# A change to a kernel

A Trainium2 kernel in raw Bass. Each change is traced through the code before it is run; then its result is given, and at the end why.

## The inputs

From the reference program:

~~~python
kernel_name = 'mk_prb_d1_jaxref_r4_a6d52a'
~~~

The reference program's inputs, by name, type and shape:

~~~text
L0_attn_x: float32 [1, 4096, 256]
L0_attn_Wq: float32 [256, 256]
L0_attn_bq: float32 [256]
L0_attn_Wk: float32 [256, 256]
L0_attn_bk: float32 [256]
L0_attn_Wv: float32 [256, 256]
L0_attn_bv: float32 [256]
L0_attn_Wo: float32 [256, 256]
L0_attn_bo: float32 [256]
L0_attn_gamma: float32 [256]
L0_attn_beta: float32 [256]
L0_attn_W1: float32 [256, 1024]
L0_attn_b1: float32 [1024]
L0_attn_W2: float32 [1024, 256]
L0_attn_b2: float32 [256]
L0_ffn_gate_w: float32 [8, 256]
L0_ffn_gate_b: float32 [8]
L0_ffn_up_w: float32 [8, 816, 256]
L0_ffn_up_b: float32 [8, 816]
L0_ffn_gp_w: float32 [8, 816, 256]
L0_ffn_gp_b: float32 [8, 816]
L0_ffn_down_w: float32 [8, 256, 816]
L0_ffn_down_b: float32 [8, 256]
~~~

## The kernel

This version passes the check below. Parts that the changes do not touch are left out, as marked.

~~~python
import concourse.bass as bass
from concourse import mybir
from collections import namedtuple
from contextlib import ExitStack
import numpy as np
F32, F32R = mybir.dt.float32, mybir.dt.float32r
I32, U32 = mybir.dt.int32, mybir.dt.uint32
ALU, ACT, AX = mybir.AluOpType, mybir.ActivationFunctionType, mybir.AxisListType
ds = bass.ds
P = 128
S, D, H, DH, WIN = 4096, 256, 8, 32, 64
KC = D // P
F1 = 4 * D
FC1 = F1 // P
E, F = 8, 816
NT = S // P
GT = 4
FILLS = 6
GN = GT * P
NG = S // GN
WT = GT + 1
WN = WT * P
# ... lines 23 to 25 left out
BT = 2 * P
NF = 2 * S // BT
NS = (2 * S + E * (P - 1)) // P - 2 * NF
NB = NF + NS
SLOTS = NF * BT + NS * P
NE = 26
SMALLS = [*range(NE + 1, NB, 2), NB - 1]
WHOLES = [b for b in range(NB) if b not in SMALLS]
ROW_OF = {b: n * BT for n, b in enumerate(WHOLES)} | {b: NF * BT + n * P for n, b in enumerate(SMALLS)}
assert len(SMALLS) == NS and WHOLES[0:NE + 1] == [*range(NE + 1)]
REC = D + 2
FCH = 7
FR = F - (FCH - 1) * P
GRW = WIN + FR
# ... lines 40 to 46 stand in the diff
BIW = 2 * FCH
EPS = 1e-5
SCALE = float(DH) ** -0.5
FAR = 1e30
C_ID, C_TRI, C_ONE, C_REV, C_TOK, C_BLK = 0, P, 2 * P, 3 * P, 3 * P + E, 3 * P + E + NT
C_EPS = C_BLK + NB
# ... lines 53 to 56 left out
def constants():
# ... lines 58 to 66 left out
    c[:, C_REV:C_REV + E] = E - np.arange(E)
    c[:, C_TOK:C_TOK + NT] = np.arange(P)[:, None] + P * np.arange(NT)[None, :]
    for part in (WHOLES, SMALLS):
# ... lines 70 to 73 left out
V = [f"V{j}" for j in range(WT)]
# ... lines 75 to 80 left out
SEGMENTS = dict(lead=LEAD, first=FIRST, mid=TURN, last=LAST, tail=TAIL)
assert all(len(uses) % 2 == 0 for uses in SEGMENTS.values())
Turn = namedtuple("Turn", "seg g f")
LEADING, OPENING, CLOSING, TRAILING = Turn("lead", 0, 0), Turn("first", 0, 0), Turn("last", NG - 1, NG - 2), Turn("tail", NG, NG - 1)
def uses_before(turn, count):
# ... lines 86 to 88 left out
    if turn.seg == "first":
        return lead
    if turn.seg == "tail":
# ... lines 92 to 101 left out
def turned_rows(turn, n):
    return 1 - n, t_count(1 - n, turn.g * GT + GT, 1 if turn.seg == "last" else 2, turn)
# ... lines 104 to 109 left out
def program(nc, x, wq, wk, wv, wo, w1, w2, gate, rows, cols, gu_rec, dw_rec, bi_rec, const, out):
    xt_dram = nc.dram_tensor("xt_dram", (KC, P, PADROWS), F32, kind="Internal").ap().rearrange("k p s -> p k s")
    xs_dram = nc.dram_tensor("xs_dram", (SLOTS, REC), F32, kind="Internal").ap()
    with ExitStack() as ctx:
        def sems(names):
            return [ctx.enter_context(nc.semaphore(n)) for n in names.split()]
        def phase():
            stack = ExitStack()
            def tile(name, shape, dtype=F32):
                return stack.enter_context(nc.sbuf_tensor(name, [P, *shape] if isinstance(shape, list) else shape, dtype))
# ... lines 120 to 122 left out
        whole, tile = phase()
        ctx.enter_context(whole)
# ... lines 125 to 127 left out
        blk_e = tile("blk_e", (1, 2 * NB), I32)
        dense, tile = phase()
        wq_s, wk_s, wv_s = (tile(n, [2, KC, D], F32R) for n in ("wq_s", "wk_s", "wv_s"))
        xwin = tile("xwin", [KC, WN])
        xw_h, xw_l = (tile(n, [KC, WN], F32R) for n in ("xw_h", "xw_l"))
        k = tile("k", [KC, WN])
# ... lines 134 to 140 left out
        gb_b = tile("gb_b", [E])
# ... lines 142 to 149 left out
        v = tile("v", [WT, H, DH])
# ... lines 151 to 153 left out
        first, tile = phase()
# ... lines 155 to 162 left out
        rt = [tile(f"rt{n}", [NT, E]) for n in range(12)]
        r1 = [tile(f"r1_{n}", [NT]) for n in range(10)]
        r8 = [tile(f"r8_{n}", [E]) for n in range(18)]
        r8i = [tile(f"r8i_{n}", [E], I32) for n in range(3)]
        rb, fold = tile("rb", [NB, E]), tile("fold", [NT, E])
        rbs, new = tile("rbs", [NB]), tile("new", [NB])
        xg_b = tile("xg_b", [GH, GT, D])
        first.close()
# ... lines 171 to 178 left out
        x2t_h, x2t_l = (tile(n, [KC, GN], F32R) for n in ("x2t_h", "x2t_l"))
        h1 = tile("h1", [2, GN])
        h_h, h_l = (tile(n, [FC1, GN], F32R) for n in ("h_h", "h_l"))
# ... lines 182 to 193 stand in the diff
        xt_h, xt_l = (tile(n, [2, KC, BT], F32R) for n in ("xt_h", "xt_l"))
        ht = tile("ht", [2, 2, FCH, BT], F32R)
        ys = tile("ys", [2, 2, D])
# ... lines 197 to 221 left out
        gu_loaded, dw_loaded, bi_loaded, xr_loaded = (sems(f"{n}_0 {n}_1") for n in ("gu_loaded", "dw_loaded", "bi_loaded", "xr_loaded"))
        gu_hi, gu_hi_act, gu_split, dw_hi, dw_split, dw_split_pool = sems("gu_hi gu_hi_act gu_split dw_hi dw_split dw_split_pool")
        silu_warm, last_split = sems("silu_warm last_split")
        ct_full, ct_hi, ct_split = sems("ct_full ct_hi ct_split")
        gu_full, gs_ready, z_ready, hf_ready, hhi_ready, h_split, pad_high = sems("gu_full gs_ready z_ready hf_ready hhi_ready h_split pad_high")
# ... lines 227 to 231 left out
        DENSE = [(wq, wq_s, KC, D), (wk, wk_s, KC, D), (wv, wv_s, KC, D), (w1, w1_s, KC, F1), (w2, w2_s, FC1, D)]
# ... lines 233 to 260 left out
        def before(b, c):
            n = FCH * b + (c - 2 if 3 <= c < FCH - 1 else c - 3 if c < 3 else 0)
            return None if isinstance(b, int) and n <= 0 else n
        def settle(eng):
            eng.sem_inc(passed[eng.engine])
        def through(b, p, n):
            return (b - p) * (n // 2) + n
        def blocks_of(eng, body):
# ... lines 269 to 271 left out
                body(i * 2 + 2, 0)
                body(i * 2 + 3, 1)
            for b in range(NE - 2, NB):
# ... lines 275 to 288 stand in the diff
            turn(OPENING)
            with eng.Fori(0, NG - 2) as f:
                turn(Turn("mid", f + 1, f))
# ... lines 292 to 294 left out
        def _(sp):
# ... lines 296 to 302 left out
            def load_small():
                sp.wait_ge(gate_zero, 1)
                sp.dma_start(gate_s[:, :, 0:E], gate).then_inc(small_loaded, 16)
                sp.dma_start(gb_b[:, :], rows[4:5, 0:E].to_broadcast([P, E])).then_inc(small_loaded, 16)
# ... lines 307 to 313 left out
            def fill(n):
                tiles = SLOTS // P
                first, last = n * tiles // FILLS, (n + 1) * tiles // FILLS
                sp.dma_start(xs_dram.rearrange("(n p) c -> p n c", p=P)[:, first:last, :],
                             across(zrec[:, :], [P, last - first, REC])).then_inc(xs_filled, 16)
            def load_group(g):
                sp.dma_start(xwin[:, :, :], xt_dram[:, :, ds(g * GN, WN)]).then_inc(win_loaded, 16)
            def store_out(g):
                sp.dma_start(out_g[ds(g, 1)].rearrange("o p t d -> p (o t) d"), xn[:, ds(g * GT, GT), :]).then_inc(out_stored, 16)
            def load_residual(g):
                sp.dma_start(xres[:, :, :], x_g[ds(g, 1)].rearrange("o p t d -> p (o t) d")).then_inc(xres_loaded, 16)
# ... lines 325 to 345 left out
            def load_record(dst, records, b, loaded):
                e = sp.value_load(blk_e[0:1, ds(b, 1)], min_val=0, max_val=E - 1)
                new = sp.value_load(blk_e[0:1, ds(b + NB, 1)], min_val=0, max_val=1)
                sp.dma_start(dst, records[ds(e, 1)].rearrange("o p w -> p (o w)"), cond=new).then_inc(loaded, 16)
            def load_gu(b, p, wait=True):
# ... lines 351 to 361 stand in the diff
                    settle(sp)
                    sp.wait_ge(y_kept, (b - 1) * 2)
                    settle(sp)
                if tiles_of(b) == 2:
                    sp.dma_start(xr[:, p], xs_dram[ds(ROW_OF[b] if isinstance(b, int) else b * BT, BT), :].rearrange("(t p) c -> p t c", p=P)).then_inc(xr_loaded[p], 16)
                else:
                    sp.dma_start(xr[:, p, 0], xs_dram[ds(ROW_OF[b], P), :]).then_inc(xr_loaded[p], 16)
            def load_dw(b, p, wait=True):
                if wait:
                    sp.wait_ge(dw_split, (b - 1) * DV)
                    settle(sp)
                    sp.wait_ge(dw_split_pool, (b - 1) * (FCH - DV))
# ... lines 374 to 382 stand in the diff
                settle(sp)
                load_record(bias[:, p], bi_rec, b, bi_loaded[p])
            def turn(at):
# ... lines 386 to 401 left out
            for b in range(2):
                load_gu(b, b, False)
# ... lines 404 to 411 left out
            b, n = m_use(f"F{FC1 - 1}", CLOSING)
            sp.wait_ge(m_full[b], n + 1)
            load_dw(0, 0, False)
# ... lines 415 to 423 stand in the diff
                load_gu(b, p)
                load_dw(b - 1, 1 - p)
                load_rows_of(b, p)
# ... lines 427 to 430 left out
            for b in range(NE - 1, NB):
                load_block(b, b % 2)
            load_dw(NB - 1, (NB - 1) % 2)
            for p in range(2):
                sp.wait_ge(y_sent[p], sent_by(NB, p))
            sp.wait_ge(out_stored, 16 * NG)
        @block.gpsimd
        def _(pool):
            def load_dense(n):
                src, _, chunks, width = DENSE[n]
# ... lines 441 to 444 left out
                pool.dma_start(raw_dense(n).rearrange("p (c n) -> p c n", c=chunks),
# ... lines 446 to 450 left out
            def split_window(g, cs):
                pool.wait_ge(win_loaded, g * 16)
                settle(pool)
                nc.gpsimd.tensor_copy(xw_h[:, :, cs], xwin[:, :, cs]).then_inc(xw_hi, 1)
                pool.wait_ge(xw_hi, g + 1)
                nc.gpsimd.tensor_tensor(xw_l[:, :, cs], xwin[:, :, cs], xw_h[:, :, cs].bitcast(F32), ALU.subtract).then_inc(xw_split, 1)
            def split_first_window():
# ... lines 458 to 460 left out
                for g, to, of in ((0, slice(WIN, WIN + GN), slice(0, GN)), (1, slice(WIN + GN, WN), slice(0, WIN))):
                    wait_copied(pool, g + 1)
                    for k in range(KC):
                        nc.gpsimd.tensor_copy(xw_h[:, k, to], xt[:, g, k, of]).then_inc(first_hi, 1)
                    pool.wait_ge(first_hi, g * KC + KC)
                    for k in range(KC):
                        ins = nc.gpsimd.tensor_tensor(xw_l[:, k, to], xt[:, g, k, of], xw_h[:, k, to].bitcast(F32), ALU.subtract)
# ... lines 468 to 470 left out
            def split_dense(n):
                _, dst, chunks, width = DENSE[n]
# ... lines 473 to 475 left out
                pieces = [slice(at, at + GN) for at in range(0, chunks * width, GN)]
                for cs in pieces:
                    ins = nc.gpsimd.tensor_copy(hi[:, cs], w[:, cs])
                ins.then_inc(wraw_hi, 1)
                pool.wait_ge(wraw_hi, n + 1)
                for cs in pieces:
                    ins = nc.gpsimd.tensor_tensor(lo[:, cs], w[:, cs], hi[:, cs].bitcast(F32), ALU.subtract)
# ... lines 483 to 498 left out
            def add_bias(g):
                for j in range(GT):
                    nc.gpsimd.tensor_tensor(xb[:, j, :], one(xn[:, ds(g * GT + j, 1), :]), bo_b, ALU.add).then_inc(xb_ready, 1)
            b, n = m_use("V4", LEADING)
            pool.wait_ge(m_full[b], n + 1)
            split_window(1, slice(WIN, WN))
# ... lines 505 to 509 left out
            big = [P, NT, E]
# ... lines 511 to 517 left out
            follow(nc.gpsimd.tensor_tensor(rt[11][:, :, :], src[:, :, :], rt[5][:, :, :], ALU.subtract))
# ... lines 519 to 528 left out
            assert done[0] == ROUTE_SLOTS
            split_dense(4)
            def scatter(g):
                for j in range(GT):
                    t = g * GT + j
                    for k in range(2):
                        nc.gpsimd.tensor_copy(stage[:, k, 0:D], one(xn[:, ds(t, 1), :])).then_inc(staged, 1)
                        nc.gpsimd.tensor_copy(stage[:, k, D:REC], one(meta[:, k, ds(t, 1), :])).then_inc(staged, 1)
                        nc.gpsimd.tensor_copy(sidx[:, k:k + 1], slot[:, k, ds(t, 1)]).then_inc(staged, 1)
# ... lines 538 to 552 left out
            with pool.Fori(0, NG - 2) as g:
# ... lines 554 to 558 left out
                split_window(g + 2, slice(WIN, WN))
# ... lines 560 to 569 left out
            def keep_meta(b, p):
                pool.wait_ge(xr_loaded[p], through(b, p, 16))
# ... lines 572 to 575 left out
            def use_meta(b, p):
                pool.wait_ge(y_kept, b * 2 + 2)
                settle(pool)
                if not isinstance(b, int) or b >= 2:
                    pool.wait_ge(y_sent[p], sent_by(b, p) if isinstance(b, int) else (b - p) * 16)
                    settle(pool)
                n = tiles_of(b)
                nc.gpsimd.tensor_copy(dest[:, 2 * p:2 * p + n], kept[:, 2 * p:2 * p + n]).then_inc(meta_ready, 1)
                nc.gpsimd.tensor_copy(wgt[:, p, 0:n], kept_w[:, p, 0:n]).then_inc(meta_ready, 1)
            def dw_low(b, p, c):
# ... lines 586 to 592 stand in the diff
                    pool.wait_ge(h_split, b * FCH + c)
                    settle(pool)
                pool.wait_ge(hhi_ready, b * FCH + (c + 1))
                n = tiles_of(b) * P
                low = ht[0:m, p, 1, c, 0:n] if c < FCH - 1 else ht[WIN:WIN + m, p, 0, c, 0:n]
                nc.gpsimd.tensor_tensor(low, hf[0:m, ring(c), 0:n], ht[0:m, p, 0, c, 0:n].bitcast(F32), ALU.subtract).then_inc(h_split, 1)
                if c == FCH - 1:
                    pool.wait_ge(h_split, b * FCH + FCH)
            def send(b, p):
                pool.wait_ge(y_ready, b + 1)
                if not isinstance(b, int) or b >= 1:
                    settle(pool)
                    pool.wait_ge(y_sent[1 - p], sent_by(b, 1 - p) if isinstance(b, int) else (b + p) * 16)
                settle(pool)
                for t in range(tiles_of(b)):
                    index = dest[:, 2 * p + t:2 * p + t + 1]
                    nc.gpsimd.indirect_dma_start(out, bass.IndirectOffsetOnAxis(index, 0), ys[:, p, t, :], None,
                                                 bounds_check=S - 1, oob_is_err=False, compute_op=ALU.add).then_inc(y_sent[p], 16)
# ... lines 611 to 618 stand in the diff
                            use_meta(b - 1, 1 - p)
                if isinstance(b, int) and b == 2:
                    pool.wait_ge(out_stored, 16 * NG)
                if not isinstance(b, int) or b >= 2:
# ... lines 623 to 628 left out
            for b in range(NE - 1, NB - 1):
                body(b, b % 2)
            last, side = NB - 1, (NB - 1) % 2
            for c in range(DV, FCH):
                dw_low(last - 1, 1 - side, c)
            keep_meta(last, side)
            use_meta(last - 1, 1 - side)
            send(last - 2, side)
            use_meta(last, side)
            send(last - 1, 1 - side)
            send(last, side)
        @block.scalar
        def _(act):
# ... lines 642 to 649 left out
            def copy_group(g):
# ... lines 651 to 655 left out
                nc.scalar.activation(xt[:, g % GH, 0, :], bank[2 * (g % 2)][:, :], ACT.Copy).then_inc(xt_copied[0], 1)
            def copy_logits(h):
                act.wait_ge(gate_full, h + 1)
                nc.scalar.activation(lt[:, h, :], bank[4 + h][:, :], ACT.Copy).then_inc(lt_copied, 1)
# ... lines 660 to 667 left out
            def v_copy(at, j):
                b, n = m_use(f"V{j}", at)
                bk = full(f"V{j}", at)
                nc.scalar.activation(v[:, j, :, :], bk[:, 0:D].rearrange("p (h d) -> p h d", d=DH), ACT.Copy).then_inc(m_free[b], 1)
            def v_late(at, j):
                b, n = late_value(at, j)
                act.wait_ge(t_full[b], n)
                nc.scalar.activation(v[:, j, :, :], t_bank[b][:, 0:D].rearrange("p (h d) -> p h d", d=DH), ACT.Copy).then_inc(t_free[b], 1)
            def v_front(at):
                b, n = m_use("V1", at)
                act.wait_ge(m_full[b], n + 1)
                nc.scalar.activation(v[:, 0, :, :], v[:, GT, :, :], ACT.Copy).then_inc(v_kept, 1)
# ... lines 680 to 686 left out
            def pt_copy(at, j, r):
                act.wait_ge(t_full[r % 2], t_count(r % 2, at.g * GT + j, r // 2 + 1, at))
                nc.scalar.activation(pt[:, r].rearrange("p a n -> p (a n)"), t_bank[r % 2][:, :], ACT.Copy).then_inc(t_free[r % 2], 1)
            def shares_copy(at, j):
                act.wait_ge(t_full[0], t_count(0, at.g * GT + j, 3, at))
                nc.scalar.activation(shares[:, j % 2, :], t_bank[0][:, 0:D], ACT.Copy).then_inc(t_free[0], 1)
            def x2_hi(at):
                for n in range(2):
                    b, uses = turned_rows(at, n)
                    act.wait_ge(t_full[b], uses)
                    nc.scalar.activation(x2t_h[:, :, n * BT:(n + 1) * BT], t_bank[b][:, :].rearrange("p (k c) -> p k c", k=KC), ACT.Copy).then_inc(m_hi, 1)
            def gelu(at):
                for c in range(FC1):
# ... lines 700 to 705 left out
                    nc.scalar.activation(h_h[:, c, :], h1[:, c % 2, :], ACT.Copy).then_inc(gelu_hi, 1)
# ... lines 707 to 711 left out
            for g in range(NG):
# ... lines 713 to 719 left out
                if g == GH + 1:
# ... lines 721 to 723 left out
                    nc.scalar.activation(nbq[:, :], col[:, 0:KC], ACT.Copy, scale=-SCALE).then_inc(nbq_ready, 1)
# ... lines 725 to 735 left out
            for j in range(2, WT):
                v_copy(LEADING, j)
            def turn(at):
                g, more = at.g, at.seg != "last"
                for j in range(GT):
# ... lines 741 to 746 left out
                    elif more:
                        v_copy(at, 2)
                    pt_copy(at, j, 2)
                    if more and j == 2:
# ... lines 751 to 754 left out
                    if more and j == 2:
# ... lines 756 to 762 left out
                    if more and j == 2:
                        v_front(at)
                        v_copy(at, 1)
                    elif more and j == GT - 1:
# ... lines 767 to 769 left out
                    if at.seg == "first" and j == 1:
# ... lines 771 to 773 left out
                if more:
# ... lines 775 to 781 left out
            def rows_hi(b, p):
                act.wait_ge(ct_full, b + 1)
                n = tiles_of(b) * P
                nc.scalar.activation(xt_h[:, p, :, 0:n], bank[4][:, :].rearrange("p (k c) -> p k c", k=KC)[:, :, 0:n], ACT.Copy).then_inc(ct_hi, 1)
# ... lines 786 to 792 left out
            def silu(b, p, c):
# ... lines 794 to 797 left out
                if c == 0 and (not isinstance(b, int) or b >= 2):
                    act.wait_ge(y_full, b - 1)
                act.wait_ge(hf_ready, b * FCH + (c + 1))
# ... lines 801 to 816 stand in the diff
                for c in range(FCH + 1):
                    if c < FCH:
                        gate_bias(b, p, c)
                    if c >= 1:
                        silu(b, p, c - 1)
                    if c == ROWS_AT and more:
# ... lines 823 to 829 stand in the diff
            for c in range(FCH - GA, FCH):
                gu_high(0, 0, c)
            rows_hi(0, 0)
# ... lines 833 to 835 left out
            dw_high(0, 0)
            wait_dense_done(act)
            for c in range(FCH - GA, FCH):
                gu_high(1, 1, c)
# ... lines 840 to 842 left out
        def _(dve):
# ... lines 844 to 870 left out
            big = [P, NT, E]
            rev = across(cst[:, C_REV:C_REV + E], big)
            logits, one1, one2 = rt[0], rt[2], rt[6]
            def add_gate_bias(h):
                dve.wait_ge(logits_full, h + 1)
                link(nc.vector.tensor_tensor(logits[:, h * NT // 2:(h + 1) * NT // 2, :].rearrange("p (n t) e -> p n t e", t=GT),
                                             bank[4 + h][:, :].rearrange("p (t n c) -> p n t c", t=GT, n=GH)[:, :, :, 0:E],
                                             gb_b[:, :].rearrange("p (a b e) -> p a b e", a=1, b=1).to_broadcast([P, GH, GT, E]), ALU.add))
# ... lines 879 to 886 left out
            def route_second():
                link(nc.vector.scalar_tensor_tensor(rt[3][:, :, :], one1[:, :, :], -3e38, logits[:, :, :], ALU.mult, ALU.add))
                pick(rt[3], r1[2], one2, rt[4], r1[3])
                link(nc.vector.tensor_tensor(rt[7][:, :, :], logits[:, :, :], spread(r1[0][:, :], big), ALU.subtract))
                link(nc.vector.tensor_tensor(r1[5][:, :], r1[2][:, :], r1[0][:, :], ALU.subtract))
                assert steps[0] == ROUTE_EXP
                link(nc.vector.tensor_tensor(rt[9][:, :, :], one1[:, :, :], one2[:, :, :], ALU.add))
                assert steps[0] == ROUTE_PICKS
# ... lines 895 to 905 left out
            def keep_counts(at):
                for n, part in enumerate((rt[3], rt[5])):
                    bk, free = full(f"C{n}", at)
                    nc.vector.tensor_copy(part[:, :, :], bk[:, 0:NT * E].rearrange("p (t e) -> p t e", e=E)).then_inc(free, 1)
# ... lines 910 to 913 left out
            def route_starts():
# ... lines 915 to 918 left out
                halves, pairs = r8[6], r8[0]
                link(nc.vector.tensor_scalar(halves[:, :], r8i[1][:, :], 1.0, None, ALU.mult))
                link(nc.vector.tensor_scalar(pairs[:, :], r8i[2][:, :], 1.0, None, ALU.mult))
                link(nc.vector.tensor_tensor(pairs[:, E - 1:E], halves[:, E - 1:E], pairs[:, E - 1:E], ALU.subtract))
                def summed(src, dsts):
                    for n, dst in enumerate(dsts):
                        ahead = 1 << n
                        link(nc.vector.tensor_tensor(dst[:, ahead:E], src[:, ahead:E], src[:, 0:E - ahead], ALU.add))
# ... lines 927 to 932 left out
                link(nc.vector.tensor_tensor(full[:, 1:E], ends[:, 1:E], ends[:, 0:E - 1], ALU.subtract))
                link(nc.vector.tensor_copy(full[:, 0:1], ends[:, 0:1]))
                single = r8[7]
                link(nc.vector.scalar_tensor_tensor(single[:, :], full[:, :], -2.0, halves[:, :], ALU.mult, ALU.add))
                link(nc.vector.tensor_scalar(single[:, :], single[:, :], 0.0, None, ALU.max))
                singles = summed(single, r8[8:11])
                link(nc.vector.tensor_tensor(r8[11][:, :], singles[:, :], single[:, :], ALU.subtract))
                link(nc.vector.tensor_tensor(r8[12][:, :], ends[:, :], full[:, :], ALU.subtract))
# ... lines 941 to 947 left out
            def route_blocks():
                pairs = slice(NE + 1, NB)
                for at, ends in ((slice(0, NB), r8[3]), (pairs, r8[10]), (slice(NB - 1, NB), r8[10])):
                    count = (at.stop - at.start) // (2 if at is pairs else 1)
                    wide = [P, count, E]
# ... lines 953 to 959 left out
                link(nc.vector.tensor_scalar(rbs[0:1, :], rbs[0:1, :], float(E - 1), None, ALU.min))
                link(nc.vector.tensor_copy(new[0:1, :], cst[0:1, C_ONE:C_ONE + NB]))
                link(nc.vector.tensor_tensor(new[0:1, 2:NB], rbs[0:1, 2:NB], rbs[0:1, 0:NB - 2], ALU.not_equal))
                link(nc.vector.tensor_copy(blk_e[0:1, NB:2 * NB], new[0:1, :]))
                nc.vector.tensor_copy(blk_e[0:1, 0:NB], rbs[0:1, :]).then_inc(slots_ready, 1)
# ... lines 965 to 968 left out
            def k_lead(n):
                c, half = n // 2, n % 2
                bk, free = full(f"K{n}", LEADING)
                nc.vector.tensor_scalar(k[:, c, half * WN // 2:(half + 1) * WN // 2], bk[:, 0:WN // 2], col[:, 2 + c:3 + c], None, ALU.add).then_inc(free, 1)
            def k_front(at):
                full("K0", at)
                nc.vector.tensor_copy(k[:, :, 0:P], k[:, :, GN:WN]).then_inc(k_kept, 1)
                dve.wait_ge(k_kept, at.g + 1)
            def k_copy(at, c):
                bk, free = full(f"K{c}", at)
                nc.vector.tensor_scalar(k[:, c, P:WN], bk[:, :], col[:, 2 + c:3 + c], None, ALU.add).then_inc(free, 1)
# ... lines 980 to 1012 left out
            def attention_stats(at, j):
# ... lines 1014 to 1021 left out
                nc.vector.scalar_tensor_tensor(x2[:, j, :], x2[:, j, :], mv2[:, j, 0:1], gam_b, ALU.subtract, ALU.mult).then_inc(scaled, 1)
# ... lines 1023 to 1029 left out
            def x2_lo(at, n):
# ... lines 1031 to 1033 left out
                cs = slice(n * BT, (n + 1) * BT)
                nc.vector.tensor_tensor(x2t_l[:, :, cs], t_bank[b][:, :].rearrange("p (k c) -> p k c", k=KC), x2t_h[:, :, cs].bitcast(F32), ALU.subtract).then_inc(t_free[b], 1)
            def gelu_lo(g, c):
                dve.wait_ge(gelu_hi, g * FC1 + (c + 1))
                nc.vector.tensor_tensor(h_l[:, c, :], h1[:, c % 2, :], h_h[:, c, :].bitcast(F32), ALU.subtract).then_inc(gelu_split, 1)
            def dense_sum(at, j):
# ... lines 1040 to 1044 left out
                nc.vector.tensor_tensor(one(xn[:, ds(at.f * GT + j, 1), :]), bk[:, 0:D], xres[:, j, :], ALU.add).then_inc(free, 1)
# ... lines 1046 to 1071 left out
            def turn(at):
                g, more = at.g, at.seg != "last"
                for j in range(GT):
                    ahead = more or j < GT - 1
                    mask = end if at.seg == "last" and j == GT - 2 else mid
# ... lines 1077 to 1079 left out
                    if j == 0 and at.seg != "first":
# ... lines 1081 to 1091 left out
                    if more and j == 2:
# ... lines 1093 to 1096 left out
                    if j == 0 and at.seg == "first":
                        wait_first_done(dve)
                        route_second()
                    elif j == 1 and at.seg == "first":
# ... lines 1101 to 1104 left out
                    elif j == 1 and at.seg != "first":
# ... lines 1106 to 1109 left out
                    if more and j == 2:
                        k_copy(at, 1)
                    if at.seg == "first":
# ... lines 1113 to 1118 left out
                if at.seg != "first":
# ... lines 1120 to 1125 left out
                if at.seg != "first":
# ... lines 1127 to 1131 left out
            turns_of(dve, turn)
            gelu_lo(NG - 1, FC1 - 1)
            def gu_high(b, p, c, chunk=FCH - 1):
                if c == 0 or chunk < FCH - 1:
# ... lines 1136 to 1153 stand in the diff
                if c == FCH - 1:
                    dve.wait_ge(last_split, c)
                n = tiles_of(b) * P
                low = ht[0:m, p, 1, c, 0:n] if c < FCH - 1 else ht[WIN:WIN + m, p, 0, c, 0:n]
                nc.vector.tensor_tensor(low, hf[0:m, ring(c), 0:n], ht[0:m, p, 0, c, 0:n].bitcast(F32), ALU.subtract).then_inc(last_split, 1)
# ... lines 1159 to 1165 stand in the diff
                if isinstance(b, int) and b == NB - 1 and n > FCH * b:
                    dve.wait_ge(last_split, n - FCH * b)
                elif n is not None:
                    dve.wait_ge(h_split, n)
# ... lines 1170 to 1176 left out
            def rows_lo(b, p):
                dve.wait_ge(ct_hi, b + 1)
                n = tiles_of(b) * P
                nc.vector.tensor_tensor(xt_l[:, p, :, 0:n], bank[4][:, :].rearrange("p (k c) -> p k c", k=KC)[:, :, 0:n], xt_h[:, p, :, 0:n].bitcast(F32),
                                        ALU.subtract).then_inc(ct_split, 1)
            def weigh(b, p):
                dve.wait_ge(y_full, b + 1)
                dve.wait_ge(meta_ready, b * 2 + 2)
                if not isinstance(b, int) or b >= 2:
                    dve.wait_ge(y_sent[p], sent_by(b, p) if isinstance(b, int) else (b - p) * 16)
                for t in range(tiles_of(b)):
                    ins = nc.vector.tensor_scalar(ys[:, p, t, :], bank[5 + p][:, t * D:(t + 1) * D], wgt[:, p, t:t + 1], None, ALU.mult)
                ins.then_inc(y_ready, 1)
            def body(b, p):
                dve.wait_ge(bi_loaded[p], through(b, p, 16))
# ... lines 1192 to 1210 stand in the diff
                    up_times_gate(0, 0, c)
                    gu_low(1, 1, c)
                    if c == ROWS_AT:
                        rows_lo(1, 1)
                    if c >= FCH - DV:
                        gu_high(2, 0, c - (FCH - DV), c - (FCH - DV))
            def body_second():
                dve.wait_ge(bi_loaded[1], 16)
                for c in range(FCH):
                    up_times_gate(1, 1, c)
                    if c == 2:
                        dw_low(0, 0)
                    if c < FCH - GA:
                        gu_low(2, 0, c)
                    if c == ROWS_AT:
                        rows_lo(2, 0)
                for c in range(FCH - GA):
                    gu_high(3, 1, c)
                for c in range(FCH - GA, FCH):
                    gu_low(2, 0, c)
            def body_last(b, p):
                dve.wait_ge(bi_loaded[p], through(b, p, 16))
                weigh(b - 2, p)
                for c in range(FCH):
# ... lines 1235 to 1237 left out
                    if c == 1:
                        dw_low(b - 1, 1 - p)
                    if c == 3:
                        dw_low(b, p)
                        dw_low_rest(b, p)
                h_low(b, p, FCH - 1)
            def gu_first(*chunks):
                for c in chunks:
                    if c < FCH - GA:
                        gu_high(0, 0, c)
                    gu_low(0, 0, c)
# ... lines 1249 to 1260 left out
            for c in range(FCH - GA):
                gu_high(1, 1, c)
# ... lines 1263 to 1269 left out
            for b in range(NE - 2, NB - 1):
                body(b, b % 2)
            body_last(NB - 1, (NB - 1) % 2)
            for b in (NB - 2, NB - 1):
                weigh(b, b % 2)
        @block.tensor
        def _(pe):
# ... lines 1277 to 1300 left out
            def take(name, at, after=()):
# ... lines 1302 to 1306 left out
                if not isinstance(n, int) or n > 0:
                    pe.wait_ge(m_free[b], n)
                return m_bank[b], m_full[b]
            every = slice(None)
            def parts(w, k, cs):
                return [w[:, part, k, cs] for part in range(2)]
            def pair(h, l, *index):
                return [h[index], l[index]]
            def query(at, c):
                bk, full = take(f"Q{c}", at)
                for k in range(KC):
                    ins = passes(bk[:, :], parts(wq_s, k, slice(c * P, (c + 1) * P)), pair(xw_h, xw_l, every, k, slice(WIN, WIN + GN)), k == 0, k == KC - 1)
                ins.then_inc(full, 1)
            def keys_lead(n):
                c, half = n // 2, n % 2
                bk, full = take(f"K{n}", LEADING)
                for k in range(KC):
                    ins = passes(bk[:, 0:WN // 2], parts(wk_s, k, slice(c * P, (c + 1) * P)),
                                 pair(xw_h, xw_l, every, k, slice(half * WN // 2, (half + 1) * WN // 2)), k == 0, k == KC - 1)
                ins.then_inc(full, 1)
            def keys(at, c):
                bk, full = take(f"K{c}", at)
                for k in range(KC):
                    ins = passes(bk[:, :], parts(wk_s, k, slice(c * P, (c + 1) * P)), pair(xw_h, xw_l, every, k, slice(P, WN)), k == 0, k == KC - 1)
                ins.then_inc(full, 1)
            def values(at, j):
                bk, full = take(f"V{j}", at)
                for k in range(KC):
                    ins = passes(bk[:, 0:D], pair(xw_h, xw_l, every, k, slice(j * P, (j + 1) * P)), parts(wv_s, k, every), k == 0, k == KC - 1)
                ins.then_inc(full, 1)
            def values_late(at, j):
                b, n = late_value(at, j)
                pe.wait_ge(t_free[b], n)
                for k in range(KC):
                    ins = passes(t_bank[b][:, 0:D], pair(xw_h, xw_l, every, k, slice(j * P, (j + 1) * P)), parts(wv_s, k, every), k == 0, k == KC - 1)
                ins.then_inc(t_full[b], 1)
            def scores(at, j):
# ... lines 1344 to 1346 left out
                for c in range(KC):
                    for r in range(PAIRS):
                        rows = slice(r * DH, (r + 1) * DH)
# ... lines 1350 to 1391 left out
            def widen(at):
                bk, full = take("F0", at)
                for n in range(2):
                    b, uses = turned_rows(at, n)
                    pe.wait_ge(t_free[b], uses + 1)
                    cs = slice(n * BT, (n + 1) * BT)
                    for k in range(KC):
                        ins = passes(bk[:, cs], parts(w1_s, k, slice(0, P)), pair(x2t_h, x2t_l, every, k, cs), k == 0, k == KC - 1)
                ins.then_inc(full, 1)
                for c in range(1, FC1):
                    bk, full = take(f"F{c}", at)
                    for k in range(KC):
                        ins = passes(bk[:, :], parts(w1_s, k, slice(c * P, (c + 1) * P)), pair(x2t_h, x2t_l, every, k, every), k == 0, k == KC - 1)
                    ins.then_inc(full, 1)
            def narrow(at, j, chunks):
# ... lines 1407 to 1417 left out
            def counts(at):
                pe.wait_ge(route, ROUTE_PICKS)
                for n, ones in enumerate((C_TRI, C_ONE)):
                    bk, full = take(f"C{n}", at)
                    nc.tensor.matmul(bk[:, 0:NT * E], cst[:, ones:ones + P], rt[9][:, :, :].rearrange("p t e -> p (t e)"), start=True, stop=True).then_inc(full, 1)
# ... lines 1423 to 1462 left out
            def turn(at):
                g, more = at.g, at.seg != "last"
# ... lines 1465 to 1528 left out
            def turn_rows(b, p):
                pe.wait_ge(xr_loaded[p], through(b, p, 16))
# ... lines 1531 to 1535 left out
            def gate_up(b, p):
                pe.wait_ge(ct_split, b + 1)
                rows = tiles_of(b) * P
                for c in range(FCH):
                    pe.wait_ge(gu_split, b * FCH + (c + 1))
# ... lines 1541 to 1552 left out
            def down(b, p):
                if isinstance(b, int) and b == 0:
                    wait_dense_done(pe)
                last = isinstance(b, int) and b == NB - 1
                pe.wait_ge(dw_split, b * DV + DV)
                if last:
                    pe.wait_ge(dw_split, b * DV + FCH)
# ... lines 1560 to 1564 left out
                for t in range(tiles_of(b)):
                    for c in range(FCH - 1):
                        if t == 0 and c >= DV and not last:
                            pe.wait_ge(dw_split_pool, b * (FCH - DV) + (c - DV + 1))
                        passes(bank[5 + p][:, t * D:(t + 1) * D], [ht[:, p, i, c, t * P:(t + 1) * P] for i in range(2)],
                               [dw_s[p][:, i, c * D:(c + 1) * D] for i in range(2)], c == 0, False)
                    if t == 0 and not last:
                        pe.wait_ge(dw_split_pool, b * (FCH - DV) + (FCH - DV))
# ... lines 1573 to 1617 left out
    for n, (name, last) in enumerate((("gp_b", 0), ("up_b", WIN))):
# ... lines 1619 to 1633 left out
~~~

## The check

Each version is built for the chip and then run in the instruction-level simulator with its race detector on. The run must end, and the outputs must be finite and agree with the reference within bounds. A version can fail by a data race, a semaphore race, a deadlock, NaN or inf, wrong values, a read of memory that it has not written, or a refusal by the build. The simulator fills memory that was never written with NaN and refuses most reads of bytes that still belong to an earlier tile. The race detector takes semaphore waits and drains, with what follows from them, as order. Queue order serves between TensorE's matmuls and transposes, except in the row-tile case below; on another engine it does not order a compute instruction's write after an earlier compute instruction's read, whatever the distance. It also counts as data races, when nothing orders them, two engines on one PSUM bank and 32-partition quadrant, reads included; two matmuls from different row tiles of one tiling mode into one bank and quadrant; and two Pool instructions in which different Q7 cores both read or both write the same 16 partitions, the cores being counted from each operand's start partition. A wait on an engine's compute instruction covers its earlier compute instructions. Most reads of SBUF or PSUM bytes last written under another tensor's name are refused, padding included.

## Change 1, to the kernel above

~~~diff
--- before.py
+++ after.py
@@ -40,7 +40,6 @@
 GUC = 2 * KC * P
 GUW = (FCH - 1) * GUC + KC * GRW
 DWW = FCH * D
-GAP = 2
 ROWS_AT = 4
 DV = 4
 GA = 3
@@ -182,12 +181,11 @@
         second.close()
         dense.close()
         third, tile = phase()
-        raw_gu = tile("raw_gu", [2, FCH - 1, GUC + GAP])
-        raw_gl = tile("raw_gl", [2, KC * GRW])
+        raw_gu = tile("raw_gu", [2, GUW])
         xr = tile("xr", [2, 2, REC])
-        raw_dw = tile("raw_dw", [2, FCH, D + GAP])
+        raw_dw = tile("raw_dw", [2, DWW])
         bias = tile("bias", [2, BIW])
-        assert 2 * (GUW + (FCH - 1) * GAP) <= 3 * 2 * KC * D + 3 * KC * WN
+        assert 2 * GUW <= 3 * 2 * KC * D + WT * D + 2 * KC * WN
         gs, hf = (tile(n, [4, BT]) for n in ("gs", "hf"))
         gu_s = [tile(n, [2, GUW], F32R) for n in ("gu_s1", "gu_s0")][::-1]
         dw_s = [tile(n, [2, DWW], F32R) for n in ("dw_s1", "dw_s0")][::-1]
@@ -275,14 +273,16 @@
                 body(b, b % 2)
         def tiles_of(b):
             return 1 if isinstance(b, int) and b in SMALLS else 2
+        def late(b):
+            return isinstance(b, int) and b - 1 in SMALLS
+        def early(b):
+            return isinstance(b, int) and b in SMALLS and not late(b)
+        def high_count(b, c):
+            return (FCH - GA) * b + (GA * sum(early(n) for n in range(b)) if isinstance(b, int) else 0) + (c + 1)
+        def high_count_act(b, c):
+            return GA * b - (GA * sum(early(n) for n in range(b)) if isinstance(b, int) else 0) + (c + 1 - (FCH - GA))
         def sent_by(b, p):
             return 16 * sum(tiles_of(n) for n in range(p, b, 2))
-        def gu_raw(p, c):
-            return raw_gu[:, p, c, 0:GUC] if c < FCH - 1 else raw_gl[:, p]
-        def dw_raw(p, first, last):
-            return raw_dw[:, p, first:last, 0:D]
-        def chunks(ap):
-            return ap.rearrange("p (c d) -> p c d", d=D)
         def gu_cols(c):
             return slice(c * GUC, (c + 1) * GUC if c < FCH - 1 else GUW)
         def turns_of(eng, turn):
@@ -351,11 +351,7 @@
                 if wait:
                     sp.wait_ge(gu_split, (b - 1) * FCH)
                 settle(sp)
-                e = sp.value_load(blk_e[0:1, ds(b, 1)], min_val=0, max_val=E - 1)
-                new = sp.value_load(blk_e[0:1, ds(b + NB, 1)], min_val=0, max_val=1)
-                whole = (FCH - 1) * GUC
-                sp.dma_start(raw_gu[:, p, :, 0:GUC], gu_rec[ds(e, 1), :, 0:whole].rearrange("o p (c w) -> p (o c) w", w=GUC), cond=new).then_inc(gu_loaded[p], 16)
-                sp.dma_start(raw_gl[:, p], gu_rec[ds(e, 1), :, whole:GUW].rearrange("o p w -> p (o w)"), cond=new).then_inc(gu_loaded[p], 16)
+                load_record(raw_gu[:, p], gu_rec, b, gu_loaded[p])
             def load_rows_of(b, p, wait=True):
                 if wait:
                     sp.wait_ge(ct_full, b - 1)
@@ -374,9 +370,9 @@
                 settle(sp)
                 e = sp.value_load(blk_e[0:1, ds(b, 1)], min_val=0, max_val=E - 1)
                 new = sp.value_load(blk_e[0:1, ds(b + NB, 1)], min_val=0, max_val=1)
-                whole, tail = slice(0, FCH - 1), slice(FCH - 1, FCH)
+                whole, tail = slice(0, DWW - D), slice(DWW - D, DWW)
                 for at, of, cs in ((slice(0, P), slice(0, P), whole), (slice(0, WIN), slice(0, WIN), tail), (slice(WIN, P), slice(0, WIN), tail)):
-                    sp.dma_start(raw_dw[at, p, cs, 0:D], dw_rec[ds(e, 1), of, cs.start * D:cs.stop * D].rearrange("o p (c d) -> p (o c) d", d=D), cond=new).then_inc(dw_loaded[p], 16)
+                    sp.dma_start(raw_dw[at, p, cs], dw_rec[ds(e, 1), of, cs].rearrange("o p w -> p (o w)"), cond=new).then_inc(dw_loaded[p], 16)
             def load_bias(b, p, wait=True):
                 if wait:
                     sp.wait_ge(z_ready, (b - 1) * FCH)
@@ -415,9 +411,9 @@
             load_bias(0, 0, False)
             load_bias(1, 1, False)
             load_dw(1, 1, False)
+            load_gu(2, 0)
             wait_dense_done(sp)
             store_out(NG - 1)
-            load_gu(2, 0)
             load_rows_of(2, 0)
             load_bias(2, 0)
             def load_block(b, p):
@@ -586,7 +582,7 @@
                 cs = slice(c * D, (c + 1) * D)
                 if c == DV:
                     pool.wait_ge(dw_hi, b * 2 + 2)
-                nc.gpsimd.tensor_tensor(dw_s[p][:, 1, cs], raw_dw[:, p, c, 0:D], dw_s[p][:, 0, cs].bitcast(F32), ALU.subtract).then_inc(dw_split_pool, 1)
+                nc.gpsimd.tensor_tensor(dw_s[p][:, 1, cs], raw_dw[:, p, cs], dw_s[p][:, 0, cs].bitcast(F32), ALU.subtract).then_inc(dw_split_pool, 1)
             def h_low(b, p, c):
                 m = P if c < FCH - 1 else FR
                 if c == FCH - 1:
@@ -611,8 +607,9 @@
             def body(b, p):
                 for c in range(FCH):
                     h_low(b, p, c)
-                    if c < FCH - DV and (not isinstance(b, int) or b >= 1):
-                        dw_low(b - 1, 1 - p, DV + c)
+                    at = 2 if early(b) else 0
+                    if at <= c < at + FCH - DV and (not isinstance(b, int) or b >= 1):
+                        dw_low(b - 1, 1 - p, DV + c - at)
                     if c == 2:
                         keep_meta(b, p)
                         if not isinstance(b, int) or b >= 1:
@@ -801,16 +798,17 @@
                 nc.scalar.activation(ht[0:m, p, 0, c, 0:n], hf[0:m, ring(c), 0:n], ACT.Copy).then_inc(hhi_ready, 1)
             def gu_high(b, p, c):
                 if c == FCH - GA:
-                    act.wait_ge(gu_loaded[p], through(b, p, 32))
+                    act.wait_ge(gu_loaded[p], through(b, p, 16))
                     if not isinstance(b, int) or b >= 2:
                         act.wait_ge(gu_full, (b - 1) * FCH)
-                nc.scalar.activation(gu_s[p][:, 0, gu_cols(c)], gu_raw(p, c), ACT.Copy).then_inc(gu_hi_act, 1)
-            def dw_high(b, p):
+                nc.scalar.activation(gu_s[p][:, 0, gu_cols(c)], raw_gu[:, p, gu_cols(c)], ACT.Copy).then_inc(gu_hi_act, 1)
+            def dw_high(b, p, halves=(0, 1)):
                 act.wait_ge(dw_loaded[p], through(b, p, 48))
                 if not isinstance(b, int) or b >= 2:
                     act.wait_ge(y_full, b - 1)
-                for first, last in ((0, DV), (DV, FCH)):
-                    nc.scalar.activation(chunks(dw_s[p][:, 0, first * D:last * D]), dw_raw(p, first, last), ACT.Copy).then_inc(dw_hi, 1)
+                for half in halves:
+                    cs = slice(DV * D, DWW) if half else slice(0, DV * D)
+                    nc.scalar.activation(dw_s[p][:, 0, cs], raw_dw[:, p, cs], ACT.Copy).then_inc(dw_hi, 1)
             def body(b, p):
                 act.wait_ge(bi_loaded[p], through(b, p, 16))
                 more = not isinstance(b, int) or b < NB - 1
@@ -823,7 +821,9 @@
                         rows_hi(b + 1, 1 - p)
                     if c == 1 and not more:
                         dw_high(b, p)
-                if more and (not isinstance(b, int) or b >= 1):
+                    if c in (1, 2) and early(b):
+                        dw_high(b - 1, 1 - p, (c - 1,))
+                if more and (not isinstance(b, int) or b >= 1) and not early(b + 1):
                     for c in range(FCH - GA, FCH):
                         gu_high(b + 1, 1 - p, c)
                     dw_high(b, p)
@@ -1136,18 +1136,18 @@
                     if not isinstance(b, int) or b >= 2:
                         dve.wait_ge(gu_full, (b - 2) * FCH + (chunk + 1))
                         settle(dve)
-                    dve.wait_ge(gu_loaded[p], through(b, p, 32))
-                nc.vector.tensor_copy(gu_s[p][:, 0, gu_cols(c)], gu_raw(p, c)).then_inc(gu_hi, 1)
+                    dve.wait_ge(gu_loaded[p], through(b, p, 16))
+                nc.vector.tensor_copy(gu_s[p][:, 0, gu_cols(c)], raw_gu[:, p, gu_cols(c)]).then_inc(gu_hi, 1)
             def gu_low(b, p, c):
-                if c < FCH - GA:
-                    dve.wait_ge(gu_hi, b * (FCH - GA) + (c + 1))
+                if c < FCH - GA or early(b):
+                    dve.wait_ge(gu_hi, high_count(b, c))
                 else:
-                    dve.wait_ge(gu_hi_act, b * GA + (c + 1 - (FCH - GA)))
-                nc.vector.tensor_tensor(gu_s[p][:, 1, gu_cols(c)], gu_raw(p, c), gu_s[p][:, 0, gu_cols(c)].bitcast(F32), ALU.subtract).then_inc(gu_split, 1)
+                    dve.wait_ge(gu_hi_act, high_count_act(b, c))
+                nc.vector.tensor_tensor(gu_s[p][:, 1, gu_cols(c)], raw_gu[:, p, gu_cols(c)], gu_s[p][:, 0, gu_cols(c)].bitcast(F32), ALU.subtract).then_inc(gu_split, 1)
             def dw_low_rest(b, p):
                 dve.wait_ge(dw_hi, b * 2 + 2)
                 cs = slice(DV * D, DWW)
-                nc.vector.tensor_tensor(chunks(dw_s[p][:, 1, cs]), dw_raw(p, DV, FCH), chunks(dw_s[p][:, 0, cs].bitcast(F32)), ALU.subtract).then_inc(dw_split, FCH - DV)
+                nc.vector.tensor_tensor(dw_s[p][:, 1, cs], raw_dw[:, p, cs], dw_s[p][:, 0, cs].bitcast(F32), ALU.subtract).then_inc(dw_split, FCH - DV)
             def h_low(b, p, c):
                 m = P if c < FCH - 1 else FR
                 dve.wait_ge(hhi_ready, b * FCH + (c + 1))
@@ -1159,7 +1159,7 @@
             def dw_low(b, p):
                 dve.wait_ge(dw_hi, b * 2 + 1)
                 cs = slice(0, DV * D)
-                nc.vector.tensor_tensor(chunks(dw_s[p][:, 1, cs]), dw_raw(p, 0, DV), chunks(dw_s[p][:, 0, cs].bitcast(F32)), ALU.subtract).then_inc(dw_split, DV)
+                nc.vector.tensor_tensor(dw_s[p][:, 1, cs], raw_dw[:, p, cs], dw_s[p][:, 0, cs].bitcast(F32), ALU.subtract).then_inc(dw_split, DV)
             def up_times_gate(b, p, c):
                 dve.wait_ge(gs_ready, b * FCH + (c + 1))
                 n = before(b, c)
@@ -1192,19 +1192,22 @@
                 more = not isinstance(b, int) or b < NB - 1
                 for c in range(FCH):
                     up_times_gate(b, p, c)
-                    if more and c < FCH - GA:
+                    if late(b + 1) and c < FCH - GA:
+                        gu_high(b + 1, 1 - p, c)
+                    if c < FCH - GA or early(b + 1):
                         gu_low(b + 1, 1 - p, c)
-                    if c == 1:
+                    if c == (3 if early(b) else 1):
                         dw_low(b - 1, 1 - p)
                     if c == 2 and (not isinstance(b, int) or b >= 2):
                         weigh(b - 2, p)
                     if more and c == ROWS_AT:
                         rows_lo(b + 1, 1 - p)
-                if not isinstance(b, int) or b < NB - 2:
-                    for c in range(FCH - GA):
+                if not isinstance(b, int) or b < NB - 2 and not late(b + 2):
+                    for c in range(FCH if early(b + 2) else FCH - GA):
                         gu_high(b + 2, p, c)
-                for c in range(FCH - GA, FCH):
-                    gu_low(b + 1, 1 - p, c)
+                if not early(b + 1):
+                    for c in range(FCH - GA, FCH):
+                        gu_low(b + 1, 1 - p, c)
             def body_first():
                 dve.wait_ge(bi_loaded[0], 16)
                 for c in range(FCH):
~~~

### Trace

1. Hunks in order.
- `GAP` removed.
- `raw_gu` becomes `[2, GUW]`, `raw_gl` removed, `raw_dw` becomes `[2, DWW]`; assert changed.
- New `late`, `early`, `high_count`, `high_count_act`; `gu_raw`, `dw_raw`, `chunks` removed.
- SP `load_gu`: one DMA, `gu_loaded[p]` +16 instead of +32.
- SP `load_dw`: flat slices, three DMAs as before.
- SP: `load_gu(2, 0)` moves above `wait_dense_done(sp)`.
- Pool `dw_low`: flat slice.
- Pool `body`: `dw_low` shifted by 2 for early b (`dw_hi`, `dw_split_pool`).
- ACT `gu_high` waits with 16; `dw_high` takes `halves`.
- ACT `body`: the tail is skipped before an early block; `dw_high(b - 1)` is split into an early body.
- DVE `gu_high`, `gu_low`, `dw_low`, `dw_low_rest`: new counts on `gu_hi`, `gu_hi_act`; flat slices.
- DVE `body`: order of `gu_high`, `gu_low`, `dw_low`.

2. Numbers. NF = 32, NS = (8192 + 1016)//128 − 64 = 7, NB = 39, SMALLS = 27, 29, 31, 33, 35, 37, 38. `late` holds for 28, 30, 32, 34, 36, 38, 39; `early` for 27, 29, 31, 33, 35, 37. FR = 48, GRW = 112, GUW = 6·512 + 224 = 3296, DWW = 1792. DVE bodies 24..37 and Pool bodies 25..37 have integer b; for register b both helpers are False and the counts reduce to the old ones.

3. Semaphore `gu_loaded`. One DMA per block gives 16; both waits use `through(b, p, 16)`: b = 2, p = 0 gives 32, two loads. `dw_loaded` stays at 48 per block, and `slice(0, 1536)` plus two tails covers all 1792 columns on 128 partitions. Each chunk read lies inside the written range.

4. Does DVE's `gu_hi` order match `high_count`? Body 24 tail: block 26, 4 increments, total 108. Body 25 tail: `early(27)`, 7 increments, total 115; `high_count(27, 6)` = 108 + 7 = 115. Body 26: the condition parses as `not int or (b < 37 and not late(b + 2))`; `late(28)` skips the tail. Body 27: `late(28)` issues `gu_high(28, 0, c)` for c < 4; `high_count(28, 0)` = 112 + 3 + 1 = 116. Then block 29 in the tail. Block 38 is issued in body 37: `high_count(38, 0)` = 152 + 18 + 1 = 171; the total before is 26·4 + 4 + 6·7 + 5·4 = 170. The counts match to the end.

5. `gu_hi_act`. ACT skips blocks 27, 29, ..., 37. Blocks 0..26 give 81. `high_count_act(28, 4)` = 84 − 3 + 1 = 82, produced in ACT body 27's tail since `early(28)` is False. Block 38: 114 − 18 + 1 = 97 = 81 + 15 + 1. `gu_split` still rises 7 per block in block order: body 26 runs all seven `gu_low(27)` in its loop; body 27 runs four, then three in the tail.

6. Write-after-read on `gu_s[p][:, 0]`. DVE `gu_high(27, 1, 0)` waits `gu_full >= 25·7 + 7 = 182`, all of PE's `gate_up(25)`, and that covers chunks 4..6 now written by DVE. `gu_high(28, 0, 0)` waits 189. Earlier DVE reads by `gu_low(b - 2)` are covered, since `gate_up` waited on `gu_split`. The raw tile: `load_gu(b)` waits `gu_split >= (b - 1)·7`, all `gu_low(b - 2)`, each of which waited for its high copy. These close.

7. `dw_hi`. ACT body 26 drops `dw_high(26)`; body 27 issues half 0 at c = 1 and half 1 at c = 2, giving 53 and 54; its tail issues `dw_high(27)`, 55 and 56. Body 36 drops, body 37 issues 36 then 37, body 38 issues 38 at c = 1. The order is intact. DVE `dw_low(26)` at c = 3 waits 53; Pool `dw_low(26, 0, 4)` at c = 2 waits 54, and c = 2, 3, 4 give chunks 4, 5, 6.

8. Is there a cycle around `dw_high(26)` in ACT body 27? It waits `y_full >= 25` (`down(24)`) and `dw_loaded[0]`. `load_dw(26)` waits `dw_split >= 100`, from DVE `dw_low(24)` in body 25, and Pool's `dw_low(24)` in Pool body 25. It follows `load_gu(27)`, which needs `gu_split >= 182`, reached at the end of DVE body 25. All precede body 27. Pool at c = 2 has done `h_low(27, 1, 2)`, needing `silu(27, 1, 2)` at ACT c = 3, after both halves. PE `down(26)` now waits on DVE c = 3 of body 27, which needs `gate_up(27)` chunk 3. This holds only if PE issues `gate_up(b + 1)` before `down(b)`; the old `dw_low(b - 1)` after `up_times_gate(b, 1)` forces that order already. PE's sequence is left out.

9. DVE body 27's `gu_high(28)` waits for `load_gu(28)`, needing `gu_split >= 189`, reached in DVE body 26. SP first passes `load_rows_of(27)`: `ct_full >= 26` and `y_kept >= 52`, both tied to block 25. No cycle appears. Pool's epilogue `dw_low(37)` waits `dw_hi >= 76`, from ACT body 37's tail.

10. Layout. Old `raw_gu` + `raw_gl` = 2·6·514 + 448 = 6616 words; the new tile has 6592. `xr` is 1032 words, `raw_dw` shrinks from 3612 to 3584. Every later third-phase tile starts 24 to 56 words lower over the closed tiles. The old assert bound is 3072 + 3840 = 6912, exactly `wq_s`, `wk_s`, `wv_s`, `xwin`, `xw_h`, `xw_l`. The new bound adds `WT * D` = 1280 for `v` in place of one window, 6912 again, yet `v` is declared after `k` and other tiles. The value is unchanged, 6592 passes, and `raw_gu` lies inside the region it held before. For the shifted tiles, what now lies under their first 24 to 56 words is declared on lines left out.

11. Moved `load_gu(2, 0)`. It writes `raw_gu[:, 0]`, which block 0's load already filled, so dense aliasing was settled for that load. It waits `gu_split >= 7`, all `gu_low(0)`. Could that depend on what SP now issues later? `store_out(NG - 1)` is awaited at Pool b = 2 and at SP's end. `wait_dense_done(sp)` depends on other engines only. `gu_low(0)` needs `load_gu(0)`, issued earlier, so SP cannot block it. The later loads stay behind `wait_dense_done`. With `cond=new` false, blocks reuse the raw data of two blocks back under the same name.

12. Legality. `tensor_copy` from F32 to F32R over chunks 4..6 on DVE has 512 or 224 columns in SBUF. The flat DMA has 3296 contiguous words per partition, and the tensor_tensor inputs start at partition 0. No new PSUM access exists.

13. Forecast. Counts on `gu_hi`, `gu_hi_act`, `dw_hi` and `gu_loaded` agree for the first, middle and last blocks, and no cycle follows from the printed lines. The riskiest new access is DVE's write of `gu_s[p][:, 0]` chunks 4..6 for early blocks, closed by `dve.wait_ge(gu_full, (b - 2) * FCH + (chunk + 1))` with `chunk = FCH - 1`. The remaining doubt is the small address shift over dense tiles in step 10. A pass is expected.

Verdict before the run: it passes the check (chance of passing: 66 in 100).

### Result

The version passed the check. It also gave the right result on a Trainium2 chip.

## Why change 1 passed

A near version failed with a data race:

~~~text
RaceCondition: Serialization hazard (Pool instruction with Q7 core 4 writing SBUF partitions 64-79 then Pool instruction with Q7 core 0 writing SBUF partitions 64-79): the earlier instruction is Pool instruction #871 and engine Pool is only synchronized with Pool instructions through #870 when the current instruction issues; two Q7 cores both reading, or both writing, the same 16 SBUF partitions at the same time can corrupt data and hang the Pool engine (seen on trn2 hardware). Make the Pool engine wait for the earlier instruction's completion before it issues the current one.
Earlier instruction:
[cut]
~~~

From that version to this one:

~~~diff
--- before.py
+++ after.py
@@ -608,5 +608,5 @@
                 for c in range(FCH):
                     h_low(b, p, c)
-                    at = 3 if early(b) else 0
+                    at = 2 if early(b) else 0
                     if at <= c < at + FCH - DV and (not isinstance(b, int) or b >= 1):
                         dw_low(b - 1, 1 - p, DV + c - at)
~~~

The tight place is the Pool queue of early blocks. For c = 6, `h_low` writes `ht[WIN:WIN + m, p, 0, c, 0:n]`, partitions 64 to 111. The check's rule counts Q7 cores from the operand's start partition, and the message names the cores in that way. Core 0 therefore writes 64-79 there, while core 4 writes them in the 128-partition `dw_low`.

The guard is `pool.wait_ge(h_split, b * FCH + c)` under `if c == FCH - 1`. It waits for `h_low` of c = 5 and covers only what Pool issued up to it. With `at = 2`, `dw_low` runs at c = 2, 3, 4, before that instruction, so it is covered. The kernel before the change had c = 0, 1, 2 under the same wait.

With `at = 3`, `dw_low` runs at c = 3, 4, 5, and the last one falls between `h_low` 5 and `h_low` 6. That fits "synchronized ... through #870": #870 is likely `h_low` 5 and #871 the chunk-6 `dw_low`; the message is cut before naming them.

The Trainium skill, GPSIMD Engine Reference, says consecutive Pool instructions are no barrier between cores. The near version on a chip: not run.

The trace in hindsight. No step tested the tightest place. Step 7 placed Pool's `dw_low` at c = 2, 3, 4 but checked only `dw_hi`, not the neighbouring `h_low` at c = 6. The count checks of steps 3 to 7 carried the forecast and recount correctly.

Step 8 is false in "`gu_split >= 182`, reached at the end of DVE body 25": 182 = 26·7 is blocks 0 to 25, finished in body 24. Step 9 is false in "189, reached in DVE body 26": it is reached in body 25. Neither changes the finding. Step 10 is also inexact: `raw_gu` grew from 6168 to 6592 words, so it lies inside what `raw_gu` and `raw_gl` held together, not inside its own old region; and by the step's own layout `xr` (from word 6592) starts over `xw_l` and `raw_dw` (from word 7624) over `k`, both on printed lines, so only the tiles from `bias` on start over tiles that may be left out.

Steps 8 (PE order), 10 (address shift) and 11 (`wait_dense_done`) rested on left-out lines; the pass settles them for this run.

To carry over. When a change moves a Pool instruction within a loop that holds a Pool write starting at a partition other than 0, list the queue order and check that the wait before the offset write names an instruction issued no earlier than the moved one.
